# A change to a kernel

A Trainium2 kernel in raw Bass. Each change is traced through the code before it is run; then its result is given, and at the end why.

## The inputs

From the reference program:

~~~python
kernel_name = 'mk_adaln_d2_jaxref_r8_d7b011'
~~~

The reference program's inputs, by name, type and shape:

~~~text
L0_attn_x: float32 [4, 512, 256]
L0_attn_qkv_w: float32 [256, 6144]
L0_attn_qkv_b: float32 [6144]
L0_attn_out_w: float32 [2048, 256]
L0_attn_out_b: float32 [256]
L0_ffn_amp_w: float32 [256, 256]
L0_ffn_amp_b: float32 [256]
L0_ffn_ph_w: float32 [256, 256]
L0_ffn_ph_b: float32 [256]
L0_ffn_ent_w: float32 [2, 256, 1024]
L0_ffn_ent_b: float32 [2, 1024]
L0_ffn_ent_pw: float32 [2, 1024, 256]
L0_ffn_ent_pb: float32 [2, 256]
L0_ffn_path_w: float32 [2, 2, 256, 256]
L0_ffn_path_b: float32 [2, 2, 256]
L0_ffn_phase: float32 [2, 2, 256]
L0_ffn_ln3_g: float32 [2, 256]
L0_ffn_ln3_b: float32 [2, 256]
L0_ffn_ln4_g: float32 [2, 256]
L0_ffn_ln4_b: float32 [2, 256]
L0_c: float32 [4, 256]
L0_wmod: float32 [256, 1536]
L1_attn_w_qkv: float32 [768, 256]
L1_attn_b_qkv: float32 [768]
L1_attn_w_out: float32 [256, 256]
L1_attn_b_out: float32 [256]
L1_ffn_lut: float32 [16]
L1_ffn_gate_idx: int32 [688, 256]
L1_ffn_up_idx: int32 [688, 256]
L1_ffn_down_idx: int32 [256, 688]
L1_c: float32 [4, 256]
L1_wmod: float32 [256, 1536]
~~~

## The kernel

This version passes the check below. Parts that the changes do not touch are left out, as marked.

~~~python
import concourse.bass as bass
from concourse import mybir
F32 = mybir.dt.float32
F16 = mybir.dt.float16
I32 = mybir.dt.int32
ALU = mybir.AluOpType
ACT = mybir.ActivationFunctionType
AX = mybir.AxisListType
ds = bass.ds
P = 128
B, S, D = 4, 512, 256
KT = D // P
TB = S // P
NT = B * TB
H = 16
HD = 128
QKW, VW = 2 * H * HD, H * HD
LE, PWN, EW = 2, 2, 1024
EC = EW // P
# ... lines 20 to 23 left out
IDXW = 2 * KT * INTER + IC * D
EPS = 1e-5
WS = 16.0
PS = 16.0
MASKED = 1e30
VALUE_UNITS = B * H
# ... lines 30 to 36 left out
C_ENTB = C_B1 + 3 * KT
NCOL = C_ENTB + LE * EC
R_OUTB, R_ENTPB, R_PATHB, R_PHASE, R_LN4G, R_LN4B, R_BOUT = 0, 1, 3, 7, 11, 12, 13
# ... lines 40 to 46 left out
class Kit:
# ... lines 48 to 50 left out
    def sem(self, name):
        self.n += 1
        return self.nc.alloc_semaphore(name)
# ... lines 54 to 56 left out
        return self.nc.alloc_sbuf_tensor_at(name, shape, dt, offset=offset)
def wait_apart(e, sem, value, passed):
    e.wait_ge(sem, value)
    if not isinstance(value, int):
        e.sem_inc(passed, 1)
def split3(pe, out, pairs, **kw):
# ... lines 63 to 65 left out
    for i, (a, b) in enumerate(terms):
        ins = pe.matmul(out, a, b, start=(i == 0), stop=(i == len(terms) - 1), **kw)
    return ins
def build(nc, A, upto=9):
# ... lines 70 to 74 left out
    def place(name, shape, dt, at=None):
# ... lines 76 to 82 left out
        assert at + n <= nc.sbuf_usable_end, (name, at + n)
# ... lines 84 to 91 left out
    x = new("x", [P, NT, D], F32)
    hT_hi = new("hT_hi", [P, KT, B * S], F16)
    hT_lo = new("hT_lo", [P, KT, B * S], F16)
    cols = new("cols", [P, NCOL], F32)
# ... lines 96 to 98 left out
    mhalf = new("mhalf", [P, NT], F32)
    stats = new("stats", [P, NT, 6], F32)
    mean = new("mean", [P, NT], F32)
    half_var = new("half_var", [P, 4, NT], F32)
    vareps = new("vareps", [P, NT], F32)
    rstd = new("rstd", [P, NT], F32)
# ... lines 105 to 109 left out
    BIG = region(128 * 1024)
    DEC = region(2 * IDXW * 2)
    WORK = region(21 * 1024)
    end = cur[0]
    assert end <= nc.sbuf_usable_end, end - nc.sbuf_usable_end
    def layout(start):
        p = [start]
        def f(name, shape, dt):
            t, _, p[0] = place(name, shape, dt, p[0])
            return t
        f.pos = p
        return f
# ... lines 122 to 129 stand in the diff
    v_lo = big0("v_lo", [P, TB, VW], F16)
    STAGE = big0.pos[0]
    stg = layout(STAGE)
    NSTAGE = 4
    stage = [stg(f"stage{i}", [P, KT * CHUNK], F32) for i in range(NSTAGE)]
    decoded = layout(DEC)
    wdec_hi = decoded("wdec_hi", [P, IDXW], F16)
    wdec_lo = decoded("wdec_lo", [P, IDXW], F16)
    idx32 = layout(DEC)("idx32", [P, IDXW], I32)
    wk0 = layout(WORK)
# ... lines 140 to 154 left out
    assert wk0.pos[0] <= end, wk0.pos[0] - end
    before = layout(DEC)
    xq0 = [before(f"xq0_{i}", [P, TB, D], F32) for i in range(2)]
    wkm = layout(WORK)
# ... lines 159 to 166 left out
    assert wkm.pos[0] <= end, wkm.pos[0] - end
    bank = [nc.alloc_psum_tensor(f"bank{i}", [P, 512], F32) for i in range(8)]
    gate_rows = nc.dram_tensor("gate_rows", [2 * 2 * B * KT, P], F32, kind="Internal").ap()
    SA, CA, GA, SB, CB, GB = (KT * i for i in range(6))
    s_passed = k.sem("waits_passed")
    def load_gate(sp, layer, which, sem):
        r0 = (layer * 2 + which) * B * KT
        src = gate_rows[r0:r0 + B * KT, :].rearrange("r d -> (r d)")
        return sp.dma_start(gate[:], bass.AP(tensor=src.tensor, offset=src.offset, ap=[[0, P], [1, B * D]])
                            ).then_inc(sem, 16)
    class LayerNorm:
        def __init__(self, tag, xq, tq, banks, layer, scale, shift):
            self.xq, self.tq, self.banks = xq, tq, banks
            self.layer, self.scale, self.shift = layer, scale, shift
            self.stats, self.vareps, self.rstd, self.xn, self.turned, self.tmp, self.hi, self.lo = (
                k.sem(f"{tag}_{n}") for n in ("stats", "vareps", "rstd", "xn", "turned", "modulated", "hi", "lo"))
        def free_slots(self, v):
            v.sem_inc(self.turned, 2 * KT)
            v.sem_inc(self.tmp, KT)
# ... lines 186 to 189 left out
        def normalise(self, v, b0):
            for sl in range(2):
                b = 2 * b0 + sl
                for t in range(TB):
                    v.bn_stats(stats[:, b * TB + t, :], x[:, b * TB + t, :]).then_inc(self.stats, 1)
                v.wait_ge(self.stats, (TB + 5) * b + TB)
                combine_stats(v, self.stats, b, (TB + 5) * b + TB, EPS).then_inc(self.vareps, 1)
            for sl in range(2):
                b = 2 * b0 + sl
                v.wait_ge(self.rstd, b + 1)
                v.wait_ge(self.turned, KT * b + KT)
                for t in range(TB):
                    v.tensor_scalar(self.xq[sl][:, t, :], x[:, b * TB + t, :], mean[:, ds(b * TB + t, 1)],
                                    rstd[:, ds(b * TB + t, 1)], ALU.subtract, ALU.mult).then_inc(self.xn, 1)
        def modulate(self, v, b0):
            for sl in range(2):
                b = 2 * b0 + sl
                for c in range(KT):
                    v.wait_ge(self.turned, 2 * KT + KT * b + c + 1)
                    v.wait_ge(self.lo, KT * b + c + 1)
                    v.tensor_scalar(self.tq[sl][:, c, :], self.banks[c][:, :],
                                    modT[:, self.layer, self.scale + c, ds(b, 1)],
                                    modT[:, self.layer, self.shift + c, ds(b, 1)], ALU.mult, ALU.add
                                    ).then_inc(self.tmp, 1)
# ... lines 214 to 229 left out
        def scalar(self, act, b0):
            for sl in range(2):
                b = 2 * b0 + sl
                for c in range(KT):
                    act.wait_ge(self.tmp, KT + KT * b + c + 1)
                    act.activation(hT_hi[:, c, ds(b * S, S)], self.tq[sl][:, c, :], ACT.Copy).then_inc(self.hi, 1)
        def tensor(self, pe, b0):
            for sl in range(2):
                b = 2 * b0 + sl
                for c in range(KT):
                    pe.wait_ge(self.tmp, KT * b + c + 1)
                    for t in range(TB):
                        if c == 0:
                            pe.wait_ge(self.xn, b * TB + t + 1)
                        ins = pe.transpose(self.banks[c][:, t * P:(t + 1) * P],
                                           self.xq[sl][:, t, c * P:(c + 1) * P], ident[:, :])
                    ins.then_inc(self.turned, 1)
        def wait_parts(self, pe, b):
            pe.wait_ge(self.lo, 2 * KT + KT * b + KT)
    def combine_stats(v, sem, b, done, eps, negative=None):
# ... lines 250 to 253 left out
        v.tensor_tensor(dif, even_mean, odd_mean, ALU.subtract).then_inc(sem, 1)
        v.tensor_tensor(tot, even_mean, odd_mean, ALU.add).then_inc(sem, 1)
        v.scalar_tensor_tensor(m2, even_m2, D * eps, odd_m2, ALU.add, ALU.add).then_inc(sem, 1)
        v.wait_ge(sem, done + 2)
        out, half = (mean, 0.5) if negative is None else (negative, -0.5)
        v.tensor_scalar(out[:, tiles], tot, half, None, ALU.mult).then_inc(sem, 1)
        v.scalar_tensor_tensor(dd, dif, 0.25, dif, ALU.mult, ALU.mult).then_inc(sem, 1)
        v.wait_ge(sem, done + 5)
        return v.scalar_tensor_tensor(vareps[:, tiles], m2, 1.0 / D, dd, ALU.mult, ALU.add)
    s_x, s_cols, s_c, s_wmod = (k.sem(n) for n in ("x_in", "cols_in", "c_in", "wmod_in"))
    s_slp = k.sem("slopes_in")
    s_stage = [k.sem(f"stage_in{i}") for i in range(NSTAGE)]
    s_whi, s_wlo = k.sem("w_hi"), k.sem("w_lo")
    s_idx, s_lut, s_mread = k.sem("idx_in"), k.sem("lut_in"), k.sem("mod_group_read")
    s_const, s_sig, s_sil, s_modp, s_mod, s_gcol, s_gturn, s_grow, s_gout = (
        k.sem(n) for n in ("consts", "sigmoid", "silu", "mod_psum", "mod_done", "gate_cols", "gate_turned",
                           "gate_row", "gate_out"))
    s_vmm, s_vhi, s_vlo = (k.sem(n) for n in ("v_mm", "v_hi_done", "v_lo_done"))
# ... lines 272 to 284 left out
    with nc.Block() as block:
        @block.sync
        def _(sp):
            sp.dma_start(cT[:], A["cT"]).then_inc(s_c, 16)
            sp.dma_start(x[:], A["x"]).then_inc(s_x, 16)
            sp.dma_start(wmod[:], A["wmod"][:, 0]).then_inc(s_wmod, 16)
            for i, (src, c, hi, lo, sign) in enumerate(chunks):
# ... lines 292 to 295 left out
                if i == NSTAGE + 1:
                    sp.wait_ge(s_modp, 2)
                    sp.dma_start(wmod[:], A["wmod"][:, 1]).then_inc(s_wmod, 16)
# ... lines 299 to 323 left out
        def chunk_parts(e, i):
            src, c, hi, lo, sign = chunks[i]
            if e is nc.scalar:
                e.wait_ge(s_stage[i % NSTAGE], 16 * (i // NSTAGE + 1))
                e.activation(chunk_view(hi, c), stage_view(i, hi), ACT.Copy, scale=sign * WS).then_inc(s_whi, 1)
# ... lines 329 to 337 left out
        def _(act):
            act.preload_act_table(ACT.Exp)
            act.wait_ge(s_c, 16)
            act.activation(sig[:], cT[:], ACT.Exp, scale=-1.0).then_inc(s_sig, 1)
# ... lines 342 to 354 left out
        def _(pe):
            def modulation(i):
# ... lines 357 to 360 left out
                for j in tiles:
                    for c in range(KT):
                        ins = pe.matmul(bank[4 + i % 2][:, j * B:(j + 1) * B], wmod[:, c, j * P:(j + 1) * P],
                                        sil[:, (layer * KT + c) * B:(layer * KT + c + 1) * B],
                                        start=(c == 0), stop=(c == KT - 1))
                ins.then_inc(s_modp, 1)
# ... lines 367 to 372 left out
            for u, (g, tt) in enumerate(first_values):
# ... lines 374 to 381 left out
                if u >= 4:
                    pe.wait_ge(s_vlo, u - 3)
# ... lines 384 to 389 left out
        def _(v):
            v.wait_ge(s_sig, 1)
            v.tensor_scalar(sig[:], sig[:], 1.0, None, ALU.add).then_inc(s_sig, 1)
# ... lines 393 to 396 left out
            def modulation(i, done):
# ... lines 398 to 403 left out
                for j in (CA, CB):
                    if j in tiles:
                        v.wait_ge(s_mod, done)
                        v.tensor_scalar(modT[:, layer, j:j + KT, :], modT[:, layer, j:j + KT, :], 1.0, None,
                                        ALU.add).then_inc(s_mod, 1)
# ... lines 409 to 423 left out
            def gates(done):
# ... lines 425 to 433 left out
                v.scalar_tensor_tensor(gcol[:], gsgn[:], -1.0, gcol[:], ALU.add, ALU.mult).then_inc(s_mod, 1)
# ... lines 435 to 437 left out
                v.scalar_tensor_tensor(gcol[:], gsgn[:], -1.0, gcol[:], ALU.add, ALU.mult).then_inc(s_gcol, 1)
                return done + 3
            for i in range(VCH, len(chunks)):
# ... lines 441 to 444 left out
                for u in (2 * (i - VCH), 2 * (i - VCH) + 1):
                    g, tt = first_values[u]
                    v.wait_ge(s_vhi, u + 1)
                    v.tensor_tensor(v_lo[:, tt, g * 512:(g + 1) * 512], vring[u % 4][:, :],
                                    v_hi[:, tt, g * 512:(g + 1) * 512], ALU.subtract).then_inc(s_vlo, 1)
# ... lines 450 to 455 left out
    if upto == 0:
        s_dbg = k.sem("dbg")
        with nc.Block() as block:
            @block.sync
            def _(sp):
                sp.dma_start(A["dbg16"].rearrange("p (a n) -> p a n", a=4)[:, 0:2, :], hT_hi[:]).then_inc(s_dbg, 16)
                sp.dma_start(A["dbg16"].rearrange("p (a n) -> p a n", a=4)[:, 2:4, :], hT_lo[:]).then_inc(s_dbg, 16)
                sp.dma_start(A["out"], x[:]).then_inc(s_dbg, 16)
                sp.dma_start(A["dbg"], gate[:]).then_inc(s_dbg, 16)
# ... lines 465 to 469 left out
    st1 = layout(STAGE)
    bcol = st1("bcol", [P, 3 * H], F32)
    idx16 = st1("idx16", [P, IDXW], F16)
    onehot = st1("onehot", [P, 2, DCHUNK], F16)
# ... lines 474 to 479 stand in the diff
        k.sem(n) for n in ("q_mm", "q_hi_done", "q_lo_done", "k_mm",
                           "k_hi_done", "k_lo_done"))
    (s_alibi, s_scored, s_masked, s_exp, s_inv, s_norm, s_turned, s_pthi, s_ptlo) = (
        k.sem(n) for n in ("alibi_ready", "scored", "masked", "exp_done", "sum_inverse", "normalised",
                           "prob_turned", "pt_hi_done", "pt_lo_done"))
    s_cmm, s_chi, s_clo, s_omm, s_oread, s_xadd = (
        k.sem(n) for n in ("ctx_mm", "ctx_hi_done", "ctx_lo_done", "out_mm", "out_read", "x_added"))
# ... lines 487 to 505 left out
    def run_steps(e, step):
# ... lines 507 to 514 left out
        with e.Fori(0, B - 1) as b:
            with e.Fori(1, 4) as g:
# ... lines 517 to 520 left out
        with e.Fori(1, 3) as g:
# ... lines 522 to 531 left out
    with nc.Block() as block:
        @block.sync
        def _(sp):
# ... lines 535 to 540 stand in the diff
                   allow_small_or_imprecise_dtypes=True).then_inc(s_dist, 1)
            g.wait_ge(s_dist, 1)
            g.affine_select(out=dist[:], in_=dist[:], pattern=[[-1, S]], compare_op=ALU.is_ge, fill=MASKED,
                            base=S - P, channel_multiplier=1).then_inc(s_dist, 1)
            g.tensor_scalar(slopes[:], slopes[:], WS * WS, 1.0, ALU.mult, ALU.mult).then_inc(s_dist, 1)
# ... lines 546 to 553 left out
            def step(n, s, nxt_b, nxt_h, prev_h, boundary, b, last=False, **_):
# ... lines 555 to 562 left out
                if boundary:
                    xb = x[:, ds(TB * (b - 1), TB), :]
                    for t in range(TB):
# ... lines 566 to 568 left out
                        g.tensor_tensor(xt, xt, gob[:, b - 1, :], ALU.add).then_inc(s_xadd, 1)
                    g.wait_ge(s_oread, 2 * b)
                    wait_apart(g, s_xadd, 5 * (b - 1) + TB, s_passed)
                    g.tensor_tensor(xb, xb, osum[:], ALU.add).then_inc(s_xadd, 1)
            run_steps(g, step)
        @block.scalar
        def _(act):
            act.preload_act_table(ACT.Exp)
            act.wait_ge(s_bcol, 3)
            def value_parts(tt, g, u):
                act.wait_ge(s_vmm, u + 1)
                return lambda bk: act.activation(v_hi[:, tt, ds(g * 512, 512)], bk[:, :], ACT.Copy
# ... lines 581 to 591 left out
            act.activation(idx16[:], idx32[:], ACT.Copy).then_inc(s_idx, 1)
# ... lines 593 to 617 left out
        def _(v):
            v.tensor_scalar(bcol[:, 0:H], cols[:, C_QKVB:C_QKVB + H], -WS, None, ALU.mult).then_inc(s_bcol, 1)
# ... lines 620 to 624 left out
            def value_lo(tt, g, u, bk):
                v.wait_ge(s_vhi, u + 1)
                v.tensor_tensor(v_lo[:, tt, ds(g * 512, 512)], bk[:, :], v_hi[:, tt, ds(g * 512, 512)],
                                ALU.subtract).then_inc(s_vlo, 1)
# ... lines 629 to 639 left out
            v.tensor_scalar(lutb[:, 0, :], lutb[:, 0, :], WS, None, ALU.mult).then_inc(s_lut, 1)
# ... lines 641 to 659 left out
            def decode_add(n, m, part, r):
                if not (isinstance(m, int) and m == FIRST):
                    w = weights(part, r)
                    v.wait_ge(s_dec, 4 * n - 8 + 2)
                    v.tensor_tensor(w, w, onehot[:, part, :], ALU.add).then_inc(s_dec, 1)
            def step(n, s, nxt_b, nxt_h, prev_h, values, tt, boundary, b, m, last=False, **_):
# ... lines 666 to 676 left out
                if prev_h is not None:
                    v.wait_ge(s_chi, n)
                    v.scalar_tensor_tensor(ctx_lo[:], pr[0][:, :], bcol[:, ds(2 * H + prev_h, 1)], ctx_hi[:],
                                           ALU.add, ALU.subtract).then_inc(s_clo, 1)
# ... lines 681 to 708 left out
        def _(pe):
# ... lines 710 to 720 left out
            def step(n, s, nxt_b, nxt_h, prev_h, values, tt, boundary, out_first, b, no_values, last=False, **_):
# ... lines 722 to 725 left out
                def turn(u):
                    o = 0
                    for j in PT_UNITS[u]:
                        for t in range(j, TB):
                            ins = pe.transpose(turned_bank[u][:, o:o + P],
                                               prob[:, SOFF[t] + j * P:SOFF[t] + (j + 1) * P], ident[:, :])
                            o += P
                    ins.then_inc(s_turned, 1)
# ... lines 734 to 742 left out
                if prev_h is not None:
# ... lines 744 to 746 left out
                    for j in range(TB):
                        o, w = JOFF[j], (TB - j) * P
                        for vp, pp in ((v_hi, pt_hi), (v_hi, pt_lo), (v_lo, pt_hi)):
                            terms.append((j, vp[:, j, ds(col, HD)], pp[:, o:o + w]))
                    for i, (j, a, p_) in enumerate(terms):
                        ins = pe.matmul(pr[0][:, j * P:512], a, p_, start=(i == 0), stop=(i == len(terms) - 1))
                    ins.then_inc(s_cmm, 1)
# ... lines 754 to 761 left out
                if not last:
# ... lines 763 to 767 left out
                    if values is not None:
                        pe.wait_ge(s_vlo, n + 13)
                    turn(2)
                if prev_h is not None:
                    if out_first and not isinstance(n, int):
                        pe.wait_ge(s_oread, 2 * b)
                    for t in range(TB):
                        for i, (ch, wh) in enumerate(((ctx_hi, wo_hi), (ctx_hi, wo_lo), (ctx_lo, wo_hi))):
                            ins = pe.matmul(oa[t // 2][:, (t % 2) * D:(t % 2 + 1) * D], ch[:, t * P:(t + 1) * P],
                                            wh[:, prev_h, :], start=(out_first and t % 2 == 0 and i == 0),
                                            stop=False, skip_group_check=True)
                    ins.then_inc(s_omm, 1)
            run_steps(pe, step)
    def dump_x():
        s_dbg = k.sem("dbg")
        with nc.Block() as block:
            @block.sync
            def _(sp):
                sp.dma_start(A["out"], x[:]).then_inc(s_dbg, 16)
                sp.wait_ge(s_dbg, 16)
# ... lines 788 to 803 stand in the diff
    brow_hi = b2("brow_hi", [1, 4, D], F16)
    brow_lo = b2("brow_lo", [1, 4, D], F16)
    gg = b2("gg", [P, B, D], F32)
    NSL = 3
# ... lines 808 to 822 stand in the diff
    (s_wrap, s_sin, s_gg, s_xb, s_h, s_hhi, s_hlo, s_mm, s_st, s_ve, s_rs, s_xn, s_tn, s_fin, s_xb2) = (
        k.sem(n) for n in ("wrapped", "sine", "gate_ln4", "x_bias", "h_new", "h_hi", "h_lo", "stage_mm",
                           "stage_stats", "stage_vareps", "stage_rstd", "stage_xn", "stage_turned",
                           "stage_gated", "x_stage_added"))
    SQRT2 = 2.0 ** 0.5
    TWO_PI = 6.283185
# ... lines 829 to 835 stand in the diff
        first()
        with e.Fori(0, LAST // NSL) as i:
            for s in range(NSL):
                body(NSL * i + s, s)
        last()
# ... lines 841 to 863 stand in the diff
            for b in range(B):
                gb_ = gate[:, b * D:(b + 1) * D]
                g.tensor_tensor(gb_, gb_, b4, ALU.mult).then_inc(s_gg, 1)
            g.wait_ge(s_gg, 2 * B)
            g.wait_ge(ln1.xn, NT)
            with g.Fori(0, B) as b:
                for t in range(TB):
                    xt = x[:, b * TB + t, :]
                    g.tensor_tensor(xt, xt, gate[:, ds(b * D, D)], ALU.add).then_inc(s_xb, 1)
            with g.Fori(0, B) as b:
# ... lines 874 to 877 left out
            def inverse(kk):
# ... lines 879 to 882 left out
                g.tensor_tensor(nmr[:, tiles], nmean[:, tiles], rstd[:, tiles], ALU.mult).then_inc(s_rs, 1)
# ... lines 884 to 893 left out
            def add_x(b):
                xb = x[:, b * TB:(b + 1) * TB, :]
                g.wait_ge(s_fin, b + 1)
                g.tensor_tensor(xb, xb, xnq[(LAST + b) % NSL][:], ALU.add).then_inc(s_xb2, 1)
            def last():
                g.wait_ge(s_xb, NT)
                inverse(NU - 2)
                inverse(NU - 1)
                for b in range(B):
                    add_x(b)
            units(g, first, body, last)
# ... lines 905 to 915 stand in the diff
                    for f in range(KT):
                        act.wait_ge(s_z, 4 * b + 2 * w + f + 1)
                        bc = (C_AMPB, C_PHB)[w] + f
                        act.activation((sigm, tanh)[w][:, f, ds(b * S, S)], bank[2 * w + f][:, :],
                                       (ACT.Sigmoid, ACT.Tanh)[w], bias=cols[:, bc:bc + 1], scale=1.0 / WS
                                       ).then_inc(s_act2, 1)
            def weight_hi(i):
                act.wait_ge(s_wp, i + 1)
# ... lines 924 to 933 stand in the diff
                act.activation(tanh[:, :, ds(b * S, S)], tanh[:, :, ds(b * S, S)], ACT.Sin, scale=PI_
                               ).then_inc(s_sin, 1)
            def sine_hi(b):
                act.wait_ge(s_h, KT * b + KT)
                for c in range(KT):
                    act.activation(hT_hi[:, c, ds(b * S, S)], sigm[:, c, ds(b * S, S)], ACT.Copy
                                   ).then_inc(s_hhi, 1)
            sine(0)
            with act.Fori(1, B) as b:
# ... lines 943 to 949 stand in the diff
                act.wait_ge(s_tn, KT * kk + KT)
                for t in range(TB):
                    col = ds((kk % B) * TB + t, 1)
                    act.activation(xnq[s][:, t, :], bank[2 * s + t // 2][:, (t % 2) * D:(t % 2 + 1) * D],
                                   ACT.Identity, bias=nmr[:, col], scale=rstd[:, col]).then_inc(s_xn, 1)
            def first():
                normalise(0, 0)
                normalise(1, 1)
            def body(j, s):
                b = j % B
                for c in range(KT):
                    act.wait_ge(s_h, KT * (B + j) + c + 1)
                    act.activation(hT_hi[:, c, ds(b * S, S)], hq[s][:, c, :], ACT.Copy).then_inc(s_hhi, 1)
                normalise(j + 2, (s + 2) % NSL)
            def last():
                normalise(NU - 2, (NU - 2) % NSL)
# ... lines 966 to 968 left out
                for t in range(TB):
                    col = (B - 1) * TB + t
                    act.activation(xnq[s][:, t, :], bank[2 * s + t // 2][:, (t % 2) * D:(t % 2 + 1) * D],
                                   ACT.Identity, bias=nmr[:, col:col + 1], scale=rstd[:, col:col + 1]
# ... lines 973 to 975 left out
        def _(pe):
            def z(b):
                ln1.wait_parts(pe, b)
                for w in range(2):
                    for f in range(KT):
                        pe.wait_ge(s_act2, 4 * b + 2 * w + f + 1)
                        split3(pe, bank[2 * w + f][:, :],
# ... lines 983 to 1007 stand in the diff
                for t in range(TB):
                    if t % 2 == 0:
                        pe.wait_ge(s_xn, TB * kk + t + 2)
# ... lines 1011 to 1018 left out
                    for br in (brow_hi, brow_lo):
                        terms.append((ones16[:, :], br[:, ds(st, 1), :].rearrange("p a d -> p (a d)")))
                    for i, (a, w) in enumerate(terms):
# ... lines 1022 to 1028 stand in the diff
            def body(j, s):
                product(j + 2, (s + 2) % NSL)
                pe.wait_ge(s_xn, NSL * TB + TB * j + TB)
                for c in range(KT):
                    pe.wait_ge(s_h, KT * (B + j - 1) + c + 1)
                    for t in range(TB):
                        ins = pe.transpose(bank[6 + c][:, t * P:(t + 1) * P], xnq[s][:, t, c * P:(c + 1) * P],
                                           ident[:, :])
                    ins.then_inc(s_tn, 1)
# ... lines 1038 to 1040 left out
            units(pe, first, body, last)
        @block.vector
        def _(v):
            ln1.free_slots(v)
# ... lines 1045 to 1051 stand in the diff
            v.tensor_scalar(turnm[:], ph, ROUND, None, ALU.add).then_inc(s_ph, 1)
            v.wait_ge(s_ph, 1)
# ... lines 1054 to 1060 stand in the diff
                                   amph_hi[:].rearrange("p a k d -> p (a k d)"),
                                   ALU.mult, ALU.subtract).then_inc(s_alo, 1)
# ... lines 1063 to 1069 stand in the diff
                    m = turnm[:, l * PWN + p_, :]
                    pw = path[:, l, p_, :, :]
                    for c in range(KT):
                        v.scalar_tensor_tensor(pw[:, c, :], m, SQRT2, pw[:, c, :], ALU.mult, ALU.mult
                                               ).then_inc(s_mod2, 1)
                    pb = brows[0:1, LE + l * PWN + p_, :]
                    v.scalar_tensor_tensor(pb, turnm[0:1, l * PWN + p_, :], SQRT2, pb, ALU.mult, ALU.mult
                                           ).then_inc(s_mod2, 1)
                    n += 3
            v.wait_ge(s_mod2, n)
            def stage_weight(i, n):
                st = ORDER[i]
                l = st // 2
                if st % 2:
                    v.tensor_tensor(wst[:], path[:, l, 0, :, :], path[:, l, 1, :, :], ALU.add).then_inc(s_mod2, 1)
                    v.tensor_tensor(wrow[:], brows[0:1, LE + 2 * l, :], brows[0:1, LE + 2 * l + 1, :], ALU.add
                                    ).then_inc(s_brow, 1)
                    n += 1
# ... lines 1088 to 1096 stand in the diff
                v.wait_ge(s_mod2, n)
                for c in range(KT):
                    diag = wst[:, c, c * P:(c + 1) * P]
                    v.tensor_tensor(diag, diag, ident[:], ALU.add).then_inc((s_mod2, s_wp)[c], 1)
                v.wait_ge(s_brow, 3 * i + 2)
                v.scalar_tensor_tensor(brow_lo[:, st, :], wrow[:], WS, brow_hi[:, st, :], ALU.mult, ALU.subtract
                                       ).then_inc(s_brow, 1)
                v.wait_ge(s_whi2, i + 1)
                v.scalar_tensor_tensor(wst_lo[:, st, :, :].rearrange("p k d -> p (k d)"),
                                       wst[:].rearrange("p k d -> p (k d)"), WS,
                                       wst_hi[:, st, :, :].rearrange("p k d -> p (k d)"), ALU.mult, ALU.subtract
                                       ).then_inc(s_wlo2, 1)
                v.wait_ge(s_brow, 3 * i + 3)
# ... lines 1110 to 1117 stand in the diff
                v.tensor_scalar(hq[2][:], th, 0.75, -2.0, ALU.is_gt, ALU.mult).then_inc(s_wrap, 1)
                v.wait_ge(s_wrap, 2 * b + 1)
                v.scalar_tensor_tensor(th, hq[2][:], 0.25, th, ALU.add, ALU.add).then_inc(s_wrap, 1)
# ... lines 1121 to 1126 left out
            wrap(0)
            with v.Fori(1, B) as b:
                v.wait_ge(s_wrap, 2 * b)
# ... lines 1130 to 1137 stand in the diff
                    v.wait_ge(s_mm, TB * kk + 2 * (t // 2) + 2)
                    v.bn_stats(stats[:, ds(b * TB + t, 1), :].rearrange("p a n -> p (a n)"),
                               bank[2 * s + t // 2][:, (t % 2) * D:(t % 2 + 1) * D]).then_inc(s_st, 1)
                v.wait_ge(s_st, (TB + 5) * kk + TB)
                combine_stats(v, s_st, b, (TB + 5) * kk + TB, EPS * WS * WS, nmean
# ... lines 1143 to 1146 left out
            def body(j, s):
                statistics(j + 2, (s + 2) % NSL)
                st = j // B
                for c in range(KT):
                    gc = C_LN + (st % 2) * 2 * LE * KT + (st // 2) * KT + c
                    v.wait_ge(s_tn, NSL * KT + KT * j + c + 1)
                    v.wait_ge(s_hlo, KT * (B + j - NSL) + c + 1)
                    v.tensor_scalar(hq[s][:, c, :], bank[6 + c][:, :], cols[:, ds(gc, 1)],
                                    cols[:, ds(gc + LE * KT, 1)], ALU.mult, ALU.add).then_inc(s_h, 1)
# ... lines 1156 to 1172 left out
    b3 = layout(BIG)
    P3 = b3.pos[0]
# ... lines 1175 to 1179 left out
    v1_hi = b3("v1_hi", [P, NT, D], F16)
    v1_lo = b3("v1_lo", [P, NT, D], F16)
    bcol1 = b3("bcol1", [P, 3 * KT], F32)
    boutb = b3("boutb", [P, D], F32)
    T3 = b3.pos[0]
# ... lines 1185 to 1208 left out
    (s_wq1, s_bout, s_gate3, s_whi3, s_wlo3, s_bc3, s_pmm, s_phi, s_plo) = (
        k.sem(n) for n in ("wq1_in", "bout_in", "gate3_in", "w1_hi", "w1_lo", "bias1_cols",
                           "proj1_mm", "proj1_hi", "proj1_lo"))
    with nc.Block() as block:
        @block.sync
        def _(sp):
            sp.dma_start(wq1[:], A["wqkv1"]).then_inc(s_wq1, 16)
            sp.dma_start(wo1[:], A["wout1"]).then_inc(s_wq1, 16)
            sp.dma_start(boutb[:], bass.AP(tensor=A["rows"].tensor, offset=R_BOUT * D, ap=[[0, P], [1, D]])
                         ).then_inc(s_bout, 16)
# ... lines 1219 to 1228 left out
        def _(act):
            act.preload_act_table(ACT.Exp)
            act.wait_ge(s_wq1, 32)
            act.activation(wq1_hi[:, :, 0:D], wq1[:, :, 0:D], ACT.Copy, scale=-WS).then_inc(s_whi3, 1)
            act.activation(wq1_hi[:, :, D:3 * D], wq1[:, :, D:3 * D], ACT.Copy, scale=WS).then_inc(s_whi3, 1)
            act.activation(wo1_hi[:], wo1[:], ACT.Copy, scale=WS).then_inc(s_whi3, 1)
            ln2.scalar(act, 0)
            act.wait_ge(s_bc3, 3)
            def projections(b):
# ... lines 1238 to 1241 left out
                for i in range(2):
                    act.wait_ge(s_pmm, 6 * b + 4 + i + 1)
                    act.activation(v1_hi[:, ds(b * TB + 2 * i, 2), :], bank[4 + i][:, :].rearrange(
                        "p (t d) -> p t d", t=2), ACT.Copy).then_inc(s_phi, 1)
# ... lines 1246 to 1250 left out
        def _(v):
# ... lines 1252 to 1259 left out
            v.scalar_tensor_tensor(wo1_lo[:], wo1[:], WS, wo1_hi[:], ALU.mult, ALU.subtract).then_inc(s_wlo3, 1)
# ... lines 1261 to 1266 left out
            def projections(b):
                for i in range(2 * KT):
                    v.wait_ge(s_phi, 6 * b + i + 1)
                    v.scalar_tensor_tensor(qk1_lo[:, i, ds(b * S, S)], bank[i][:, :], bcol1[:, i:i + 1],
                                           qk1_hi[:, i, ds(b * S, S)], ALU.add, ALU.subtract).then_inc(s_plo, 1)
# ... lines 1272 to 1281 left out
        def _(pe):
            def projections(b):
# ... lines 1284 to 1289 left out
                for i in range(2):
                    pe.wait_ge(s_plo, 6 * b + 4 + i + 1)
                    for t in (2 * i, 2 * i + 1):
                        tok = b * S + t * P
                        ins = split3(pe, bank[4 + i][:, (t % 2) * D:(t % 2 + 1) * D],
                                     [((hT_hi[:, c, ds(tok, P)], hT_lo[:, c, ds(tok, P)]),
                                       (wq1_hi[:, c, 2 * D:3 * D], wq1_lo[:, c, 2 * D:3 * D])) for c in range(KT)])
                    ins.then_inc(s_pmm, 1)
# ... lines 1298 to 1303 left out
    (s_sc1, s_mn1, s_mb1, s_ex1, s_iv1, s_nm1, s_tn1, s_th1, s_tl1, s_cm1, s_ch1, s_cl1, s_om1, s_or1, s_xa1,
     s_gb1) = (
        k.sem(n) for n in ("scored1", "min1", "min1_scaled", "exp1", "inverse1", "normalised1", "turned1",
# ... lines 1307 to 1309 left out
    TRB = (4, 5, 0, 1)
# ... lines 1311 to 1314 left out
        step(B, first=False, last=True)
    with nc.Block() as block:
# ... lines 1317 to 1337 left out
        def _(act):
            act.preload_act_table(ACT.Exp)
            def step(i, first, last):
                if not last:
                    for t in range(TB):
                        act.wait_ge(s_mb1, TB * i + t + 1)
                        act.activation(prob1[:, t, :], bank[t][:, :], ACT.Exp, bias=sminb[:, t:t + 1],
                                       scale=-SCALE1, accum_out=ssum1[:, t:t + 1]).then_inc(s_ex1, 1)
# ... lines 1346 to 1389 left out
        def _(pe):
            def step(i, first, last):
# ... lines 1392 to 1401 left out
                if not first:
# ... lines 1403 to 1411 left out
                    for q in range(2):
                        for t in (2 * q, 2 * q + 1):
                            ins = split3(pe, bank[2 + q][:, (t % 2) * D:(t % 2 + 1) * D],
# ... lines 1415 to 1417 left out
                if not last:
                    pe.wait_ge(s_nm1, TB * i + TB)
                    for j in range(TB):
                        for t in range(TB):
                            ins = pe.transpose(bank[TRB[j]][:, t * P:(t + 1) * P],
# ... lines 1423 to 1440 left out
        k.sem(n) for n in ("gate4_in", "gate_mm", "up_mm", "silu_done", "product", "m_hi", "m_lo", "down_mm",
                           "down_read", "x_final", "stored"))
# ... lines 1443 to 1448 left out
    with nc.Block() as block:
# ... lines 1450 to 1531 left out
        def _(pe):
# ... lines 1533 to 1542 left out
            def down(b):
                pe.wait_ge(s_mlo, 2 + IC * b + IC)
                for q in range(2):
                    pe.wait_ge(s_dread, 2 * b + q + 1)
                    for t in (2 * q, 2 * q + 1):
# ... lines 1548 to 1553 left out
                        ins = split3(pe, bank[4 + q][:, (t % 2) * D:(t % 2 + 1) * D], pairs)
# ... lines 1555 to 1614 left out
~~~

## The check

Each version is built for the chip and then run in the instruction-level simulator with its race detector on. The run must end, and the outputs must be finite and agree with the reference within bounds. A version can fail by a data race, a semaphore race, a deadlock, NaN or inf, wrong values, a read of memory that it has not written, or a refusal by the build. The simulator fills memory that was never written with NaN and refuses most reads of bytes that still belong to an earlier tile.

## Change 1, to the kernel above

~~~diff
--- before.py
+++ after.py
@@ -122,8 +122,10 @@
     big0 = layout(BIG)
     wqk_hi = big0("wqk_hi", [P, KT, QKW], F16)
     wqk_lo = big0("wqk_lo", [P, KT, QKW], F16)
+    WV = big0.pos[0]
     wv_hi = big0("wv_hi", [P, KT, VW], F16)
     wv_lo = big0("wv_lo", [P, KT, VW], F16)
+    WO = big0.pos[0]
     wo_hi = big0("wo_hi", [P, H, D], F16)
     wo_lo = big0("wo_lo", [P, H, D], F16)
     v_hi = big0("v_hi", [P, TB, VW], F16)
@@ -474,6 +476,16 @@
     outb = st1("outb", [P, D], F32)
     gob = st1("gob", [P, B, D], F32)
     osum = st1("osum", [P, TB, D], F32)
+    early = layout(WV)
+    entwT = [early("entwT0", [P, EC, D], F32)]
+    entpw = [early("entpw0", [P, EC, D], F32)]
+    assert early.pos[0] <= WO
+    tail = layout(st1.pos[0])
+    rows = tail("rows", [P, 6, D], F32)
+    amph = tail("amph", [P, 2, KT, D], F32)
+    assert tail.pos[0] <= DEC
+    s_rows2, s_amph = (k.sem(n) for n in ("rows_in", "amph_in"))
+    s_ent = [k.sem(f"ent{l}_in") for l in range(LE)]
     s_dec = k.sem("decoded")
     s_rows, s_bcol, s_dist, s_gob = (k.sem(n) for n in ("outb_in", "bias_cols", "dist", "gate_bias"))
     (s_qmm, s_qhi, s_qlo, s_kmm, s_khi, s_klo) = (
@@ -535,6 +547,14 @@
             sp.dma_start(outb[:], bass.AP(tensor=A["rows"].tensor, offset=R_OUTB * D, ap=[[0, P], [1, D]])
                          ).then_inc(s_rows, 16)
             sp.wait_ge(s_rows, 16)
+            for r0, n in ((R_PHASE, 4), (R_LN4G, 2)):
+                sp.dma_start(rows[:, r0 - R_PHASE:r0 - R_PHASE + n, :].rearrange("p r d -> p (r d)"),
+                             bass.AP(tensor=A["rows"].tensor, offset=r0 * D, ap=[[0, P], [1, n * D]])
+                             ).then_inc(s_rows2, 16)
+            sp.dma_start(amph[:], A["amph"]).then_inc(s_amph, 16)
+            sp.wait_ge(s_vlo, VALUE_UNITS)
+            sp.dma_start(entwT[0][:], A["entwT"][:, 0]).then_inc(s_ent[0], 16)
+            sp.dma_start(entpw[0][:], A["entpw"][:, 0]).then_inc(s_ent[0], 16)
         @block.gpsimd
         def _(g):
             g.iota(dist[:], pattern=[[-1, S]], base=S - P, channel_multiplier=1,
@@ -788,16 +808,16 @@
     if upto == 1:
         dump_x()
         return
-    b2 = layout(BIG)
-    amph = b2("amph", [P, 2, KT, D], F32)
+    b2a = layout(BIG)
+    entwT.append(b2a("entwT1", [P, EC, D], F32))
+    entpw.append(b2a("entpw1", [P, EC, D], F32))
+    path = b2a("path", [P, LE, PWN, KT, D], F32)
+    brows = b2a("brows", [1, 6, D], F32)
+    wst = b2a("wst", [P, KT, D], F32)
+    assert b2a.pos[0] <= WV
+    b2 = layout(WO)
     amph_hi = b2("amph_hi", [P, 2, KT, D], F16)
     amph_lo = b2("amph_lo", [P, 2, KT, D], F16)
-    entwT = b2("entwT", [P, LE, EC, D], F32)
-    entpw = b2("entpw", [P, LE, EC, D], F32)
-    path = b2("path", [P, LE, PWN, KT, D], F32)
-    rows = b2("rows", [P, 6, D], F32)
-    brows = b2("brows", [1, 6, D], F32)
-    wst = b2("wst", [P, KT, D], F32)
     wst_hi = b2("wst_hi", [P, 4, KT, D], F16)
     wst_lo = b2("wst_lo", [P, 4, KT, D], F16)
     wrow = b2("wrow", [1, D], F32)
@@ -808,15 +828,15 @@
     xnq = [b2(f"xnq{i}", [P, TB, D], F32) for i in range(NSL)]
     hq = [b2(f"hq{i}", [P, KT, S], F32) for i in range(NSL)]
     tanh = b2("tanh", [P, KT, B * S], F32)
-    turnm = b2("turnm", [P, LE * PWN, D], F32)
-    nmr = b2("nmr", [P, NT], F32)
-    nmean = b2("nmean", [P, NT], F32)
+    assert b2.pos[0] <= st1.pos[0], b2.pos[0] - st1.pos[0]
     wk2 = layout(WORK)
+    nmr = wk2("nmr", [P, NT], F32)
+    nmean = wk2("nmean", [P, NT], F32)
+    turnm = wk2("turnm", [P, LE * PWN, D], F32)
     sigm = wk2("sigm", [P, KT, B * S], F32)
-    assert b2.pos[0] <= DEC and wk2.pos[0] <= end, (b2.pos[0] - DEC, wk2.pos[0] - end)
+    assert wk2.pos[0] <= end, wk2.pos[0] - end
     ln1 = LayerNorm("ln1", xnq[0:2], hq[0:2], bank[6:8], 0, CB, SB)
-    (s_amph, s_rows2, s_path, s_ent, s_gate2) = (k.sem(n) for n in ("amph_in", "rows_in", "path_in", "ent_in",
-                                                                   "gate2_in"))
+    s_path, s_gate2 = (k.sem(n) for n in ("path_in", "gate2_in"))
     (s_ahi, s_alo, s_ph, s_mod2, s_wp, s_whi2, s_wlo2, s_wmm, s_brow, s_wready, s_z, s_act2) = (
         k.sem(n) for n in ("amph_hi_done", "amph_lo_done", "phase_turns", "path_mod", "stage_w", "stage_w_hi",
                            "stage_w_lo", "ent_product", "bias_row", "stage_w_ready", "z_psum", "z_act"))
@@ -829,7 +849,7 @@
     PI_ = 3.1415925
     ROUND = 12582912.0
     g4, b4 = rows[:, 4, :], rows[:, 5, :]
-    ORDER = (1, 3, 0, 2)
+    ORDER = (0, 1, 3, 2)
     NU = 4 * B
     LAST = 3 * B
     def units(e, first, body, last):
@@ -841,23 +861,18 @@
     with nc.Block() as block:
         @block.sync
         def _(sp):
-            sp.dma_start(amph[:], A["amph"]).then_inc(s_amph, 16)
-            for r0, n in ((R_PHASE, 4), (R_LN4G, 2)):
-                sp.dma_start(rows[:, r0 - R_PHASE:r0 - R_PHASE + n, :].rearrange("p r d -> p (r d)"),
-                             bass.AP(tensor=A["rows"].tensor, offset=r0 * D, ap=[[0, P], [1, n * D]])
-                             ).then_inc(s_rows2, 16)
             sp.dma_start(brows[:].rearrange("p r d -> p (r d)"), A["rows"][:, R_ENTPB * D:R_PHASE * D]
-                         ).then_inc(s_rows2, 16)
+                         ).then_inc(s_path, 16)
             sp.dma_start(path[:], A["path"]).then_inc(s_path, 16)
             load_gate(sp, 0, 1, s_gate2)
-            sp.dma_start(entwT[:], A["entwT"]).then_inc(s_ent, 16)
-            sp.dma_start(entpw[:], A["entpw"]).then_inc(s_ent, 16)
+            sp.dma_start(entwT[1][:], A["entwT"][:, 1]).then_inc(s_ent[1], 16)
+            sp.dma_start(entpw[1][:], A["entpw"][:, 1]).then_inc(s_ent[1], 16)
         @block.gpsimd
         def _(g):
             ln1.gpsimd(g, 0)
             ln1.gpsimd(g, 1)
             g.wait_ge(s_gate2, 16)
-            g.wait_ge(s_rows2, 48)
+            g.wait_ge(s_rows2, 32)
             for b in range(B):
                 g.tensor_tensor(gg[:, b, :], gate[:, b * D:(b + 1) * D], g4, ALU.mult).then_inc(s_gg, 1)
             g.wait_ge(s_gg, B)
@@ -905,11 +920,11 @@
         @block.scalar
         def _(act):
             act.preload_act_table(ACT.Sin)
+            act.wait_ge(s_amph, 16)
+            act.activation(amph_hi[:], amph[:], ACT.Copy, scale=WS).then_inc(s_ahi, 1)
             act.wait_ge(s_ph, 2)
             act.activation(turnm[:], turnm[:], ACT.Sin, scale=-TWO_PI).then_inc(s_ph, 1)
             act.preload_act_table(ACT.Sigmoid)
-            act.wait_ge(s_amph, 16)
-            act.activation(amph_hi[:], amph[:], ACT.Copy, scale=WS).then_inc(s_ahi, 1)
             ln1.scalar(act, 0)
             def z_act(b):
                 for w in range(2):
@@ -924,10 +939,9 @@
                 act.activation(wst_hi[:, ORDER[i], :, :], wst[:], ACT.Copy, scale=WS).then_inc(s_whi2, 1)
             z_act(0)
             ln1.scalar(act, 1)
-            with act.Fori(1, B) as b:
+            for b in range(1, B):
+                weight_hi(b - 1)
                 z_act(b)
-            weight_hi(0)
-            weight_hi(1)
             act.preload_act_table(ACT.Sin)
             def sine(b):
                 act.wait_ge(s_wrap, 2 * b + 2)
@@ -943,7 +957,6 @@
                 sine(b)
                 sine_hi(b - 1)
             sine_hi(B - 1)
-            weight_hi(2)
             weight_hi(3)
             def normalise(kk, s):
                 act.wait_ge(s_rs, 2 * kk + 2)
@@ -983,25 +996,26 @@
                                [((amph_hi[:, w, c, f * P:(f + 1) * P], amph_lo[:, w, c, f * P:(f + 1) * P]),
                                  (hT_hi[:, c, ds(b * S, S)], hT_lo[:, c, ds(b * S, S)]))
                                 for c in range(KT)]).then_inc(s_z, 1)
+            def ent_product(l):
+                pe.wait_ge(s_ent[l], 32)
+                for dt in range(KT):
+                    for kc in range(EC):
+                        ins = pe.matmul(bank[4][:, dt * D:(dt + 1) * D], entwT[l][:, kc, dt * P:(dt + 1) * P],
+                                        entpw[l][:, kc, :], start=(kc == 0), stop=(kc == EC - 1))
+                for kc in range(EC):
+                    ins = pe.matmul(bank[5][0:1, 0:D], cols[:, C_ENTB + l * EC + kc:C_ENTB + l * EC + kc + 1],
+                                    entpw[l][:, kc, :], start=(kc == 0), stop=(kc == EC - 1))
+                ins.then_inc(s_wmm, 1)
+            ent_product(0)
             ln1.tensor(pe, 0)
             pe.wait_ge(s_alo, 1)
             z(0)
             ln1.tensor(pe, 1)
             with pe.Fori(1, B) as b:
                 z(b)
-            pe.wait_ge(s_ent, 32)
+            pe.wait_ge(s_wready, 1)
+            ent_product(1)
             pe.wait_ge(s_act2, 4 + 4 * B)
-            for l in range(LE):
-                if l == 1:
-                    pe.wait_ge(ln1.tmp, KT + KT * B)
-                for dt in range(KT):
-                    for kc in range(EC):
-                        ins = pe.matmul(bank[5 * l + dt][:, 0:D], entwT[:, l, kc, dt * P:(dt + 1) * P],
-                                        entpw[:, l, kc, :], start=(kc == 0), stop=(kc == EC - 1))
-                for kc in range(EC):
-                    ins = pe.matmul(bank[5 * l + 2][0:1, 0:D], cols[:, C_ENTB + l * EC + kc:C_ENTB + l * EC + kc + 1],
-                                    entpw[:, l, kc, :], start=(kc == 0), stop=(kc == EC - 1))
-                ins.then_inc(s_wmm, 1)
             def product(kk, s):
                 st, b = kk // B, kk % B
                 pe.wait_ge(s_hlo, KT * kk + KT)
@@ -1022,7 +1036,7 @@
                         ins = pe.matmul(out, a, w, start=(i == 0), stop=(i == len(terms) - 1))
                     ins.then_inc(s_mm, 1)
             def first():
-                pe.wait_ge(s_wready, LE + 1)
+                pe.wait_ge(s_wready, 2 * LE - 1)
                 product(0, 0)
                 product(1, 1)
                 pe.wait_ge(s_wready, 2 * LE)
@@ -1045,7 +1059,8 @@
             v.sem_inc(s_act2, 4)
             v.sem_inc(s_xn, NSL * TB)
             v.sem_inc(s_tn, NSL * KT)
-            v.wait_ge(s_rows2, 48)
+            ln1.normalise(v, 0)
+            v.wait_ge(s_rows2, 32)
             ph = rows[:, 0:4, :]
             v.tensor_scalar(ph, ph, 1.0 / 6.283185307179586, 0.125, ALU.mult, ALU.add).then_inc(s_mod2, 1)
             v.wait_ge(s_mod2, 1)
@@ -1054,7 +1069,6 @@
             v.scalar_tensor_tensor(turnm[:].rearrange("p a d -> p (a d)"), turnm[:].rearrange("p a d -> p (a d)"),
                                    -ROUND, ph.rearrange("p a d -> p (a d)"), ALU.add, ALU.subtract
                                    ).then_inc(s_ph, 1)
-            ln1.normalise(v, 0)
             v.wait_ge(s_ahi, 1)
             v.scalar_tensor_tensor(amph_lo[:].rearrange("p a k d -> p (a k d)"),
                                    amph[:].rearrange("p a k d -> p (a k d)"), WS,
@@ -1063,7 +1077,7 @@
             ln1.modulate(v, 0)
             ln1.vector(v, 1)
             v.wait_ge(s_ph, 3)
-            v.wait_ge(s_path, 16)
+            v.wait_ge(s_path, 32)
             n = 1
             for l in range(LE):
                 for p_ in range(PWN):
@@ -1088,9 +1102,9 @@
                 else:
                     v.wait_ge(s_wmm, l + 1)
                     for c in range(KT):
-                        v.tensor_copy(wst[:, c, :], bank[5 * l + c][:, 0:D]).then_inc(s_mod2, 1)
+                        v.tensor_copy(wst[:, c, :], bank[4][:, c * D:(c + 1) * D]).then_inc(s_mod2, 1)
                     n += 2
-                    v.tensor_tensor(wrow[:], bank[5 * l + 2][0:1, 0:D], brows[0:1, l, :], ALU.add
+                    v.tensor_tensor(wrow[:], bank[5][0:1, 0:D], brows[0:1, l, :], ALU.add
                                     ).then_inc(s_brow, 1)
                 v.wait_ge(s_brow, 3 * i + 1)
                 v.tensor_scalar(brow_hi[:, st, :], wrow[:], WS, None, ALU.mult).then_inc(s_brow, 1)
@@ -1110,8 +1124,8 @@
                 v.wait_ge(s_wlo2, i + 1)
                 v.sem_inc(s_wready, 1)
                 return n + 1
-            n = stage_weight(0, n)
-            n = stage_weight(1, n)
+            for i in range(3):
+                n = stage_weight(i, n)
             def wrap(b):
                 th = tanh[:, :, ds(b * S, S)]
                 v.wait_ge(s_act2, 4 + 4 * b + 4)
@@ -1130,8 +1144,7 @@
                 wrap(b)
                 sine_times(b - 1)
             sine_times(B - 1)
-            n = stage_weight(2, n)
-            n = stage_weight(3, n)
+            stage_weight(3, n)
             def statistics(kk, s):
                 b = kk % B
                 for t in range(TB):
~~~

### Trace

1. Hunks in order.
- 122: records offsets WV and WO.
- 474: places entwT0 and entpw0 from WV, and rows and amph after st1. Creates s_rows2, s_amph and s_ent[0..1].
- 535: sync in the attention block loads rows, amph and, after s_vlo, the layer 0 ent pair.
- 788/808: splits the old b2 into b2a (from BIG) and b2 (from WO). nmr, nmean and turnm go to WORK.
- 829: ORDER becomes (0, 1, 3, 2).
- 841: brows moves onto s_path, the layer 1 ent pair goes on s_ent[1], and gpsimd waits s_rows2 at 32.
- 905/924/943: scalar runs amph_hi first and interleaves weight_hi with z_act.
- 983/1022: PE gets ent_product(l) on banks 4 and 5; s_wready waits are 1, 3, 4.
- 1045–1130: vector moves normalise forward, waits s_path at 32, reads banks 4/5, and runs three stages before wrap.

2. Space, offsets from BIG. wqk_hi and wqk_lo take 2*4096*2 = 16384 each, so WV = 32768. wv_hi and wv_lo take 8192 each, so WO = 49152. The early pair is 8*256*4 = 8192 twice, ending exactly at 49152; `assert early.pos[0] <= WO` holds with equality. b2a is 8192 + 8192 + path 8192 + brows 6144 + wst 2048 = 32768, again exactly WV.

3. b2 from WO: amph_hi/lo 4096, wst_hi/lo 8192, wrow 1024, brow_hi/lo 4096, gg 4096, xnq 12288, hq 12288, tanh 16384. The sum is 62464, ending at 111616. STAGE = 49152 + 16384 + 32768 = 98304. st1 ends at 98304 + 192 + 9216 + idx16 + onehot, so idx16 + onehot must be at least 3904. The tail adds 6144 + 4096 = 10240 and must end by 131072, so idx16 + onehot may be at most 13120. INTER and DCHUNK are left out, so the sum cannot be formed; the window is broad. WORK: 64 + 64 + 4096 + 16384 = 20608 against 21504, which fits.

4. Does the early load hit wv while it is read? The wait is `sp.wait_ge(s_vlo, VALUE_UNITS)`, with VALUE_UNITS = 4*16 = 64. The first block counts 12 units (3 groups by 4 tiles). In attention `pe.wait_ge(s_vlo, n + 13)` pairs step n with unit n + 12; the 4 units left of the first batch and 48 units for the three later batches bring the last to s_vlo = 64. Each v_lo follows v_hi (`v.wait_ge(s_vhi, u + 1)`), which follows the value matmuls (`act.wait_ge(s_vmm, u + 1)`). At 64 the last matmul reading wv is complete, and the value is reachable. The sync section of this block has nothing after these loads.

5. Do the rows and amph loads at attention start collide? They sit beyond osum and below DEC. Their earlier use was the stage buffers of the first block, whose consumers ran in that earlier block. Printed st1 buffers end before them. In the next block b2 ends by st1.pos, by its assert. Entw0 lies between b2a's end and b2's start. So a load still in flight across the block boundary overlaps nothing, and each reader waits: `pe.wait_ge(s_ent[l], 32)`, `act.wait_ge(s_amph, 16)`, `v.wait_ge(s_rows2, 32)`.

6. DMA counts. rows is two loads, so 32 is full; the vector and gpsimd waits both say 32. brows plus path is 32, matching `v.wait_ge(s_path, 32)`. Each s_ent has two loads, 32. The Trainium skill's DMA page warns that partial counts prove nothing; every wait here is for the whole total. gpsimd reads only rows 4 and 5, so losing brows from its wait matters nothing. brows is first read after s_path.

7. amph_hi before Sin on scalar: it needs only s_amph, so it cannot stall on vector. Vector waits s_ahi after its second s_ph increment; scalar then waits s_ph 2 for Sin. No cycle. amph_lo reads amph and amph_hi after s_ahi. Copy under the Sin table is legal: the Trainium skill's activation page puts copy in every set.

8. normalise(v, 0) moved ahead of rows. It waits turned at 2 and 4; free_slots gave 2*KT = 4 already. rstd comes from gpsimd's first call, presumably; that body is left out, but gpsimd still starts with it. The slot xnq[0:2] is untouched by the phase work. No loss.

9. Could scalar, vector and PE deadlock now? Scalar: scalar(0), z_act(0), scalar(1), weight_hi(0), z_act(1), weight_hi(1), z_act(2), weight_hi(2), z_act(3). Vector after vector(1) runs stages 0, 1, 2. Stage 0 has st 0 and waits s_wmm 1, from ent_product(0), PE's first work. It sets s_wp to 1; weight_hi(0) gives s_whi2 = 1, and stage 0 finishes with s_wready = 1. Stage 1 (st 1) and stage 2 (st 3) use path and brows, so they need no ent_product from PE.

10. PE in the meantime: z(1) waits s_act2 5 to 8, met by 4 + z_act(0). z(2) waits 9 to 12, met by z_act(1), which follows only weight_hi(0). z(3) needs z_act(2), after weight_hi(1), after stage 1's s_wp. z_act(3) follows weight_hi(2). All advance. Then PE waits s_wready 1 and runs ent_product(1), and s_act2 reaches 20 = 4 + 4*B.

11. The tail of the chain: vector wrap(0) waits s_act2 8, and the last wrap 20; scalar's sine waits s_wrap and is past z_act(3). stage_weight(3) has st 2, l = 1, waits s_wmm 2 from ent_product(1), issued before any product. weight_hi(3) stands after sine_hi(B - 1), which waits s_h from sine_times, before stage 3 on vector. PE's first() needs s_wready 3 for product(0,0) and (1,1), using stage 0 only; then 4. Stages 1, 2 and 3 are used after that wait. No circle.

12. PSUM banks. z uses 0–3, ln1 uses 6–7, ent 4–5. ent_product(1) overwrites banks that stage 0 read; s_wready 1 is incremented after `v.wait_ge(s_mod2, n)` for the copies and the s_brow waits for wrow. The product with s = 2 hits banks 4 and 5 only after s_wready 4, hence after stage 3's reads. Two groups share bank 4: dt 0 is complete before dt 1 starts, and per the Trainium skill's PSUM page a start clears bits and not data, so columns 0–255 survive.

13. Counts and indices. s_mod2 begins at 13 after path: stage 0 adds 2 + 1, stages 1 and 2 add 1 + 1, stage 3 adds 3; n tracks these. s_brow is 3 per stage in both branches. wst_hi uses ORDER[i] and wst_lo uses st = ORDER[i], the same slot. wst is rewritten only after s_whi2 and s_wlo2 at i + 1. ORDER is a permutation, and l + 1 matches s_wmm since st 0 precedes st 2.

14. Weighing. No fault found in the printed lines. The remaining doubt is the st1 space window and the left-out LayerNorm and run_steps lines. The riskiest new access is the layer 0 ent load over wv inside the attention block, closed by `sp.wait_ge(s_vlo, VALUE_UNITS)`. The forecast is that the version should pass.

Verdict before the run: it passes the check (chance of passing: 87 in 100).

### Result

The version passed the check.

## Why change 1 passed

A near version failed with a semaphore race:

~~~text
SemaphoreRace: SP (I-5567) increments semaphore 137:ent_in from 32 to 48 and is not ordered after PE (I-6275)'s wait for it >= 32, which can be met by SP (I-693) (incremented it to 16), SP (I-694) (incremented it to 32) and also by SP (I-694) (incremented it to 32) and this update: on hardware the wait may pass after either.
~~~

From that version to this one:

~~~diff
--- before.py
+++ after.py
@@ -485,5 +485,6 @@
     amph = tail("amph", [P, 2, KT, D], F32)
     assert tail.pos[0] <= DEC
-    s_rows2, s_amph, s_ent = (k.sem(n) for n in ("rows_in", "amph_in", "ent_in"))
+    s_rows2, s_amph = (k.sem(n) for n in ("rows_in", "amph_in"))
+    s_ent = [k.sem(f"ent{l}_in") for l in range(LE)]
     s_dec = k.sem("decoded")
     s_rows, s_bcol, s_dist, s_gob = (k.sem(n) for n in ("outb_in", "bias_cols", "dist", "gate_bias"))
@@ -553,6 +554,6 @@
             sp.dma_start(amph[:], A["amph"]).then_inc(s_amph, 16)
             sp.wait_ge(s_vlo, VALUE_UNITS)
-            sp.dma_start(entwT[0][:], A["entwT"][:, 0]).then_inc(s_ent, 16)
-            sp.dma_start(entpw[0][:], A["entpw"][:, 0]).then_inc(s_ent, 16)
+            sp.dma_start(entwT[0][:], A["entwT"][:, 0]).then_inc(s_ent[0], 16)
+            sp.dma_start(entpw[0][:], A["entpw"][:, 0]).then_inc(s_ent[0], 16)
         @block.gpsimd
         def _(g):
@@ -865,6 +866,6 @@
             sp.dma_start(path[:], A["path"]).then_inc(s_path, 16)
             load_gate(sp, 0, 1, s_gate2)
-            sp.dma_start(entwT[1][:], A["entwT"][:, 1]).then_inc(s_ent, 16)
-            sp.dma_start(entpw[1][:], A["entpw"][:, 1]).then_inc(s_ent, 16)
+            sp.dma_start(entwT[1][:], A["entwT"][:, 1]).then_inc(s_ent[1], 16)
+            sp.dma_start(entpw[1][:], A["entpw"][:, 1]).then_inc(s_ent[1], 16)
         @block.gpsimd
         def _(g):
@@ -939,8 +940,7 @@
             z_act(0)
             ln1.scalar(act, 1)
-            with act.Fori(1, B) as b:
+            for b in range(1, B):
+                weight_hi(b - 1)
                 z_act(b)
-            for i in range(3):
-                weight_hi(i)
             act.preload_act_table(ACT.Sin)
             def sine(b):
@@ -998,5 +998,5 @@
                                 for c in range(KT)]).then_inc(s_z, 1)
             def ent_product(l):
-                pe.wait_ge(s_ent, 32 * (l + 1))
+                pe.wait_ge(s_ent[l], 32)
                 for dt in range(KT):
                     for kc in range(EC):
~~~

The change could most easily have broken at the entity loads, which are now split across two blocks: layer 0 is issued in the attention block and layer 1 in the next.

The near version counted all four on one semaphore. PE's layer 0 wait, `pe.wait_ge(s_ent, 32 * (l + 1))`, is for 32. The message says SP (I-693) and SP (I-694) bring ent_in to 16 and 32. SP (I-5567) takes it from 32 to 48 and is not ordered after PE (I-6275)'s wait for >= 32. I-5567 is likely the layer 1 `entwT` load.

The rule in the message is that a wait must not be one that either the intended update or a later one, ordered after neither the wait nor the updates it counts, can meet. The Trainium skill's DMA page gives the chip's reason: engines finish independently, so a later DMA's early +1s can fill the count while an earlier one is still landing. It advises one semaphore per in-flight slot. A stale read on the chip is not run.

`s_ent = [k.sem(f"ent{l}_in") for l in range(LE)]` with `pe.wait_ge(s_ent[l], 32)` ends this. Each semaphore receives exactly two loads, 32 in all, so only their full completion meets the wait.

The trace in hindsight. The forecast was right. Step 6 decided it: "Each s_ent has two loads, 32" with "every wait here is for the whole total" is what the near version lacks. It did not ask whether the other layer's loads could meet the wait, and step 14 ranked the load over wv as riskier. Recounted: 32768 and 49152 for WV and WO, 62464 for b2, 20608 for WORK, s_act2 20, s_mod2 13 before the stages. Whether step 3's window is met rests on the unprinted INTER and DCHUNK, step 4's pairing on the left-out body of `run_steps`, step 8's rstd on a left-out body ("presumably"). The pass settles these in the simulator, including that the build's asserts held.

To carry over. When DMA loads that shared a wait are split across blocks, check for each wait whether a later load on the same semaphore, ordered after neither the wait nor the loads it counts, can also raise the count; a separate semaphore per load group, awaited at its full total, closes it.
